# A change to a kernel

A Trainium2 kernel in Tile for eight cores. Each change is traced through the code before it is run; then its result is given, and at the end why.

## The inputs

From the reference program:

~~~python
kernel_name = 'mk_decoder_postln_d1_seqx_r4_a7bde1'
~~~

The reference program's inputs, by name, type and shape, before any split over the cores:

~~~text
x: bfloat16 [16, 100, 256]
ctx_1024: bfloat16 [16, 361, 256]
L0_attn_Wq: bfloat16 [256, 256]
L0_attn_bq: bfloat16 [256]
L0_attn_Wk: bfloat16 [256, 256]
L0_attn_bk: bfloat16 [256]
L0_attn_Wv: bfloat16 [256, 256]
L0_attn_bv: bfloat16 [256]
L0_attn_Wo: bfloat16 [256, 256]
L0_attn_bo: bfloat16 [256]
L0_attn_Wd: bfloat16 [64, 64]
L0_attn_bd: bfloat16 [64]
L0_attn_Wg: bfloat16 [64, 256]
L0_attn_bg: bfloat16 [64]
L0_attn_Wgp: bfloat16 [256, 64]
L0_attn_bgp: bfloat16 [256]
L0_xattn_Wq: bfloat16 [256, 256]
L0_xattn_bq: bfloat16 [256]
L0_xattn_Wkv: bfloat16 [256, 512]
L0_xattn_bkv: bfloat16 [512]
L0_xattn_Wout: bfloat16 [256, 256]
L0_xattn_bout: bfloat16 [256]
L0_ffn_W_r: bfloat16 [256, 256]
L0_ffn_W_k: bfloat16 [256, 256]
L0_ffn_W_v: bfloat16 [256, 256]
L0_ffn_mu_r: bfloat16 [256]
L0_ffn_mu_k: bfloat16 [256]
~~~

## The kernel

This version passes the check below.

~~~python
import contextlib
import concourse.bass as bass
from concourse import mybir
F = mybir.dt.float32
B = mybir.dt.bfloat16
A = mybir.AluOpType
AF = mybir.ActivationFunctionType
AX = mybir.AxisListType
T = 100
D = 256
LC = 361
CH = (128, 128, 105)
EPS = 1e-5
def input_shard_spec():
    mesh = ("core_a", "core_b", "hbm")
    return {"x": (mesh, None, None), "ctx_1024": (mesh, None, None)}
def kernel(tc, ins, outs):
    nc = tc.nc
    out = outs[0]
    V, S, PE, G = nc.vector, nc.scalar, nc.tensor, nc.gpsimd
    with contextlib.ExitStack() as stack:
        sb = stack.enter_context(tc.sbuf_pool(name="sb", bufs=1))
        wk = stack.enter_context(tc.sbuf_pool(name="wk", bufs=2))
        ps = stack.enter_context(tc.psum_pool(name="ps", bufs=8))
        stack.enter_context(nc.allow_low_precision("bf16 operands"))
        stack.enter_context(nc.allow_non_contiguous_dma("small vectors"))
        def bank(shape, dt=F):
            return ps.tile(shape, dt, name="bank", tag="bank")
        ident = sb.tile([128, 128], B, name="ident")
        ones = sb.tile([128, 200], B, name="ones")
        ind = sb.tile([128, 8], F, name="ind")
        zrow = sb.tile([1, 272], B, name="zrow")
        nhalf = sb.tile([128, 1], F, name="nhalf")
        par = sb.tile([128, 2], F, name="par")
        warm = sb.tile([1, 1], F, name="warm")
        x = sb.tile([T, 2, D], B, name="x")
        wq = sb.tile([128, 2, D], B, name="wq")
        wkk = sb.tile([128, 2, D], B, name="wkk")
        brows = sb.tile([1, 4, D], B, name="brows")
        NR = 6
        rows = sb.tile([NR, D], B, name="rows")
        R_BV, R_MUR, R_MUK, R_BGP, R_BD, R_BG = range(NR)
        bdw = sb.tile([128, 128], B, name="bdw")
        wg = sb.tile([64, D], B, name="wg")
        wgp = sb.tile([128, 2, 64], B, name="wgp")
        bkv2 = sb.tile([2, D], B, name="bkv2")
        wkv = sb.tile([128, 2, 2 * D], B, name="wkv")
        wxq = sb.tile([128, 2, D], B, name="wxq")
        wxo = sb.tile([128, 2, D], B, name="wxo")
        ctxT = sb.tile([128, 2, 736], B, name="ctxT")
        ctxt2 = sb.tile([128, 2, 16], B, name="ctxt2")
        v = sb.tile([T, 2, 8, 33], B, name="v")
        vaug = sb.tile([128, 2, 3, 16, 17], B, name="vaug")
        x2T = [sb.tile([128, 2, 128], B, name=f"x2T{b}") for b in range(2)]
        ptT = {(b, c): sb.tile([T, 432], B, name=f"ptT{b}{c}") for b in range(2) for c in range(2)}
        pT = [sb.tile([128, 3, 4, 432], B, name=f"pT{b}") for b in range(2)]
        qx = {(c, b): sb.tile([128, 416], B, name=f"qx{c}{b}") for c in range(2) for b in range(2)}
        xT = sb.tile([128, 2, 2, T], B, name="xT")
        wqT = sb.tile([128, 2, D], B, name="wqT")
        wkT = sb.tile([128, 2, D], B, name="wkT")
        kT = sb.tile([128, 2, 2, T], B, name="kT")
        BIAS = ("L0_attn_bq", "L0_attn_bo", "L0_xattn_bout", "L0_xattn_bq")
        sg = {}
        def row(r, key, n=D, off=0):
            nc.gpsimd.dma_start(out=rows[r : r + 1, off : off + n], in_=ins[key][:].unsqueeze(0))
        def wT(key):
            t = sb.tile([128, 2, D], B, name=key + "_T")
            nc.sync.dma_start_transpose(out=t[:], in_=ins[key][:, :])
            return t
        stack.enter_context(tc.manual_schedule())
        nc.sync.dma_start(out=x[:], in_=ins["x"].rearrange("b s d -> s b d"))
        nc.scalar.dma_start(out=wq[:], in_=ins["L0_attn_Wq"].rearrange("(c p) i -> p c i", p=128))
        nc.sync.dma_start(out=wkk[:], in_=ins["L0_attn_Wk"].rearrange("(c p) i -> p c i", p=128))
        nc.gpsimd.dma_start(out=brows[:, 0, :], in_=ins[BIAS[0]][:].unsqueeze(0))
        V.memset(ones[:], 1.0)
        V.memset(ident[:], 1.0)
        G.affine_select(out=ident[:], in_=ident[:], pattern=[[1, 128]], compare_op=A.is_equal,
                        fill=0.0, base=0, channel_multiplier=-1)
        V.memset(ind[:], 1.0)
        G.affine_select(out=ind[:], in_=ind[:], pattern=[[-16, 8]], compare_op=A.is_ge,
                        fill=0.0, base=0, channel_multiplier=1)
        G.affine_select(out=ind[:], in_=ind[:], pattern=[[16, 8]], compare_op=A.is_ge,
                        fill=0.0, base=15, channel_multiplier=-1)
        V.memset(rows[:], 0.0)
        V.memset(nhalf[:], -0.5)
        V.memset(bdw[:], 0.0)
        for b in range(2):
            for c in range(2):
                V.memset(qx[c, b][:], 0.0)
        V.tensor_reduce(out=par[:], in_=ind[:].rearrange("p (j t) -> p t j", t=2), axis=AX.X, op=A.add)
        V.memset(v[:, :, :, 32:33], 1.0)
        wvT = wT("L0_attn_Wv")
        ctxf = ins["ctx_1024"].rearrange("b s d -> (b s) d")
        nc.sync.dma_start_transpose(out=ctxT[:, :, 0:720], in_=ctxf[0:720, :])
        nc.sync.dma_start_transpose(out=ctxt2[:], in_=ctxf[706:722, :])
        woT = wT("L0_attn_Wo")
        wrT = wT("L0_ffn_W_r")
        wfkT = wT("L0_ffn_W_k")
        wfvT = wT("L0_ffn_W_v")
        nc.scalar.dma_start(out=wkv[:], in_=ins["L0_xattn_Wkv"].rearrange("(c p) o -> p c o", p=128))
        S.activation(out=warm[:], in_=nhalf[0:1], func=AF.Exp)
        nc.gpsimd.dma_start(out=wg[:], in_=ins["L0_attn_Wg"][:, :])
        nc.gpsimd.dma_start(out=wgp[:], in_=ins["L0_attn_Wgp"].rearrange("(c p) i -> p c i", p=128))
        row(R_BG, "L0_attn_bg", 64)
        row(R_BGP, "L0_attn_bgp")
        row(R_BD, "L0_attn_bd", 64)
        row(R_BD, "L0_attn_bd", 64, 64)
        row(R_BV, "L0_attn_bv")
        row(R_MUR, "L0_ffn_mu_r")
        row(R_MUK, "L0_ffn_mu_k")
        nc.gpsimd.dma_start(out=bdw[0:64, 0:64], in_=ins["L0_attn_Wd"][:, :])
        nc.gpsimd.dma_start(out=bdw[64:128, 64:128], in_=ins["L0_attn_Wd"][:, :])
        for i in range(1, 4):
            nc.gpsimd.dma_start(out=brows[:, i, :], in_=ins[BIAS[i]][:].unsqueeze(0))
        nc.gpsimd.dma_start(out=bkv2[:], in_=ins["L0_xattn_bkv"].rearrange("(a b) -> a b", a=2))
        for b in range(2):
            for c in range(2):
                G.memset(ptT[b, c][:, 400:432], 0.0)
        G.memset(vaug[:, :, :, :, 16:17], 1.0)
        G.memset(zrow[:], 0.0)
        for b in range(2):
            G.memset(pT[b][:, :, :, 400:432], 0.0)
            G.memset(x2T[b][:, :, 0:1], 0.0)
        qp, kp = {}, {}
        def qbias(co):
            qp[co] = bank([128, 2, T])
            PE.matmul(out=qp[co][:].rearrange("p b q -> p (b q)"), lhsT=brows[0:1, 0, 128 * co : 128 * co + 128],
                      rhs=ones[0:1, 0:200], start=True, stop=False)
        def qproj(co):
            for ci in range(2):
                PE.matmul(out=qp[co][:], lhsT=wqT[:, ci, 128 * co : 128 * co + 128], rhs=xT[:, ci], start=False, stop=ci == 1)
        def kproj(co):
            kp[co] = bank([128, 2, T])
            for ci in range(2):
                PE.matmul(out=kp[co][:], lhsT=wkT[:, ci, 128 * co : 128 * co + 128], rhs=xT[:, ci], start=ci == 0, stop=ci == 1)
        def qxcopy(co, b, eng):
            for j in range(4):
                r = slice(32 * j, 32 * j + 32)
                eng(out=qx[co, b][r, T * j : T * j + T], in_=qp[co][r, b, :])
        pt = bank([128, 200])
        for i in range(11):
            PE.matmul(out=pt[:], lhsT=ones[:, 0:128], rhs=ones[:, 0:200], start=True, stop=True)
        pt = bank([128, 2, 2, T], B)
        for c in range(2):
            for b in range(2):
                PE.transpose(out=pt[:, c, b, :], in_=x[:, b, 128 * c : 128 * c + 128], identity=ident[0:T, 0:T])
        V.tensor_copy(out=xT[:], in_=pt[:])
        qbias(0)
        qbias(1)
        for src, dst, eng, pt in ((wq, wqT, S.copy, bank([128, 2, D], B)), (wkk, wkT, V.tensor_copy, bank([128, 2, D], B))):
            for ci in range(2):
                for co in range(2):
                    PE.transpose(out=pt[:, ci, 128 * co : 128 * co + 128],
                                 in_=src[:, co, 128 * ci : 128 * ci + 128], identity=ident[:])
            eng(out=dst[:], in_=pt[:])
        nc.scalar.dma_start(out=wxq[:], in_=ins["L0_xattn_Wq"].rearrange("(c p) o -> p c o", p=128))
        nc.scalar.dma_start(out=wxo[:], in_=ins["L0_xattn_Wout"].rearrange("(c p) o -> p c o", p=128))
        sg = {}
        pl = {}
        def scores(b, c):
            p = bank([128, 3, T])
            for t in range(3):
                PE.matmul(out=p[:, t, :], lhsT=qx[c, b][:, 128 * t : 128 * t + 128], rhs=kT[:, c, b, :], start=True, stop=True)
            s = sb.tile([128, 3, T], F, name=f"s{b}{c}")
            S.copy(out=s[:], in_=p[:])
            sg[b, c] = [s[:, t, :] for t in range(3)]
        def scores_left():
            p = bank([128, T])
            for b in range(2):
                for c in range(2):
                    r = 32 * (2 * b + c)
                    PE.matmul(out=p[r : r + 32, :], lhsT=qx[c, b][:, 384:416], rhs=kT[:, c, b, :],
                              start=True, stop=True, tile_position=(0, r))
            s = sb.tile([128, T], F, name="sl")
            S.copy(out=s[:], in_=p[:])
            sg["l"] = [s[:]]
        qproj(0)
        kproj(0)
        qproj(1)
        kproj(1)
        qxcopy(0, 0, S.copy)
        V.tensor_copy(out=kT[:, 0], in_=kp[0][:])
        V.tensor_copy(out=kT[:, 1], in_=kp[1][:])
        scores(0, 0)
        qxcopy(1, 0, V.tensor_copy)
        qxcopy(0, 1, S.copy)
        scores(0, 1)
        qxcopy(1, 1, S.copy)
        scores_left()
        scale = 32 ** -0.5
        def topk_softmax(key):
            s = sg[key]
            n = len(s)
            nm = f"{key}".replace("(", "").replace(")", "").replace(", ", "")
            m8 = sb.tile([128, n, 8], F, name="m8" + nm)
            ng = sb.tile([128, n], F, name="ng" + nm)
            e = sb.tile([128, n, T], B, name="e" + nm)
            r = sb.tile([128, n, T], F, name="r" + nm)
            m8b = sb.tile([128, n, 8], F, name="m8b" + nm)
            p = sb.tile([128, n, T], B, name="p" + nm)
            pl[key] = p
            for t in range(n):
                V.max(out=m8[:, t, :], in_=s[t])
                yield
            V.tensor_scalar(out=ng[:], in0=m8[:, :, 0], scalar1=-scale, scalar2=None, op0=A.mult)
            for t in range(n):
                S.activation(out=e[:, t, :], in_=s[t], func=AF.Exp, bias=ng[:, t : t + 1], scale=scale)
            yield
            for t in range(n + 1):
                if t < n:
                    V.match_replace(out=r[:, t, :], in_to_replace=m8[:, t, :], in_values=s[t], imm_value=-3e38)
                    yield
                if t > 0:
                    V.max(out=m8b[:, t - 1, :], in_=r[:, t - 1, :])
                    yield
            for t in range(n):
                V.scalar_tensor_tensor(out=p[:, t, :], in0=s[t], scalar=m8b[:, t, 1:2], in1=e[:, t, :],
                                       op0=A.is_ge, op1=A.mult)
                yield
        def run(g, n=None):
            for _ in range(1000 if n is None else n):
                if next(g, run) is run:
                    return
        def vproj():
            vp = bank([T, 2, 8, 32])
            for b in range(2):
                for ci in range(2):
                    PE.matmul(out=vp[:, b].rearrange("k h d -> k (h d)"), lhsT=xT[:, ci, b, :], rhs=wvT[:, ci, :],
                              start=ci == 0, stop=ci == 1)
            S.copy(out=v[:, :, :, 0:32], in_=vp[:])
        woe = [None, None]
        brow = [None, None]
        ii32 = sb.tile([128, 128], B, name="bdmi")
        cols = sb.tile([128, 2, NR], F, name="cols")
        xm = sb.tile([128, 2, 2], B, name="xm")
        wgT = sb.tile([128, 2, 64], B, name="wgT")
        wgpT = sb.tile([64, 2, 128], B, name="wgpT")
        g = sb.tile([128, 2, 2], F, name="g")
        gd = sb.tile([128, 2, 2], B, name="gd")
        bvc = sb.tile([128, 2], B, name="bvc")
        def gate_a():
            pt = bank([128, 128], B)
            for c in range(2):
                PE.transpose(out=pt[:, 64 * c : 64 * c + 64], in_=wg[:, 128 * c : 128 * c + 128], identity=ident[0:64, 0:64])
            S.copy(out=wgT[:].rearrange("p c i -> p (c i)"), in_=pt[:])
            pt = bank([64, 2, 128], B)
            for c in range(2):
                PE.transpose(out=pt[:, c, :], in_=wgp[:, c, :], identity=ident[:])
            S.copy(out=wgpT[:].rearrange("p c i -> p (c i)"), in_=pt[:].rearrange("p c i -> p (c i)"))
            pm = bank([128, 2, 2])
            for c in range(2):
                for b in range(2):
                    PE.matmul(out=pm[:, c, b : b + 1], lhsT=x[:, b, 128 * c : 128 * c + 128], rhs=ones[0:T, 0:1],
                              start=True, stop=True)
            V.tensor_scalar(out=xm[:], in0=pm[:], scalar1=1.0 / T, scalar2=None, op0=A.mult)
        def gate_b():
            pt = bank([128, 2, NR], B)
            for c in range(2):
                PE.transpose(out=pt[:, c, :], in_=rows[:, 128 * c : 128 * c + 128], identity=ident[0:NR, 0:NR])
            S.copy(out=cols[:], in_=pt[:])
            ph = bank([64, 2])
            for c in range(2):
                PE.matmul(out=ph[:], lhsT=wgT[:, c, :], rhs=xm[:, c, :], start=c == 0, stop=c == 1)
            hb = sb.tile([64, 1], F, name="hb")
            G.tensor_scalar(out=hb[:], in0=cols[0:64, 0, R_BG : R_BG + 1], scalar1=0.5, scalar2=None, op0=A.mult)
            th = sb.tile([64, 2], F, name="th")
            S.activation(out=th[:], in_=ph[:], func=AF.Tanh, bias=hb[:], scale=0.5)
            sg_ = sb.tile([64, 2], B, name="sgm")
            G.tensor_scalar(out=sg_[:], in0=th[:], scalar1=0.5, scalar2=0.5, op0=A.mult, op1=A.add)
            G.tensor_tensor(out=ii32[:], in0=bdw[:], in1=ident[:], op=A.subtract)
            G.tensor_copy(out=bvc[:], in_=cols[:, :, R_BV])
            return sg_
        def gate_c(sg_):
            pg = bank([128, 2, 2])
            for c in range(2):
                PE.matmul(out=pg[:, c, :], lhsT=wgpT[:, c, :], rhs=sg_[:], start=True, stop=True)
            for c in range(2):
                V.tensor_scalar(out=g[:, c, :], in0=pg[:, c, :], scalar1=cols[:, c, R_BGP : R_BGP + 1], scalar2=None, op0=A.add)
            G.tensor_scalar(out=gd[:], in0=g[:], scalar1=cols[:, 0, R_BD : R_BD + 1], scalar2=None, op0=A.mult)
        def gate_d(b):
            gw = sb.tile([128, 2, D], B, name=f"gw{b}")
            pw = bank([128, 2, D])
            for c in range(2):
                S.activation(out=gw[:, c, :], in_=woT[:, c, :], func=AF.Copy, scale=g[:, c, b : b + 1])
            for c in range(2):
                PE.matmul(out=pw[:, c, :], lhsT=ident[:], rhs=woT[:, c, :], start=True, stop=False)
                PE.matmul(out=pw[:, c, :], lhsT=ii32[:], rhs=gw[:, c, :], start=False, stop=True)
            w = sb.tile([128, 2, D], B, name=f"woe{b}")
            S.copy(out=w[:], in_=pw[:])
            woe[b] = w
            pb = bank([1, D])
            PE.matmul(out=pb[:], lhsT=ones[0:1, 0:1], rhs=brows[:, 1, :], start=True, stop=False)
            for c in range(2):
                PE.matmul(out=pb[:], lhsT=gd[:, c, b : b + 1], rhs=woT[:, c, :], start=False, stop=False)
            for c in range(2):
                PE.matmul(out=pb[:], lhsT=bvc[:, c : c + 1], rhs=w[:, c, :], start=False, stop=c == 1)
            br = sb.tile([1, D], B, name=f"brow{b}")
            S.copy(out=br[:], in_=pb[:])
            brow[b] = br
        kxT = sb.tile([128, 2, 2, 384], B, name="kxT")
        xbrow = sb.tile([1, D], B, name="xbrow")
        wvx = wkv[:].rearrange("p c (o s) -> p c s o", s=2)
        def context_k(b):
            for hf in range(2):
                p = bank([128, LC])
                for ci in range(2):
                    PE.matmul(out=p[:], lhsT=wvx[:, ci, 0, 128 * hf : 128 * hf + 128],
                              rhs=ctxT[:, ci, LC * b : LC * b + LC], start=ci == 0, stop=ci == 1)
                S.copy(out=kxT[:, hf, b, 0:LC], in_=p[:])
        def context_v(b):
            for ch in range(3):
                n = CH[ch]
                p = bank([n, 16, 16])
                for ci in range(2):
                    PE.matmul(out=p[:].rearrange("k h d -> k (h d)"),
                              lhsT=ctxT[:, ci, LC * b + 128 * ch : LC * b + 128 * ch + n],
                              rhs=wvx[:, ci, 1, :], start=ci == 0, stop=ci == 1)
                S.copy(out=vaug[0:n, b, ch, :, 0:16], in_=p[:])
        def context_b():
            pt = bank([128, 2], B)
            PE.transpose(out=pt[:], in_=bkv2[:].rearrange("a (o s) -> a s o", s=2)[:, 1, :], identity=ident[0:2, 0:2])
            xbv = sb.tile([128, 2], B, name="xbv")
            S.copy(out=xbv[:], in_=pt[:])
            pb = bank([1, D])
            PE.matmul(out=pb[:], lhsT=ones[0:1, 0:1], rhs=brows[:, 2, :], start=True, stop=False)
            for c in range(2):
                PE.matmul(out=pb[:], lhsT=xbv[:, c : c + 1], rhs=wxo[:, c, :], start=False, stop=c == 1)
            S.copy(out=xbrow[:], in_=pb[:])
        wr2 = sb.tile([128, 2, 2, D], B, name="wr2")
        wk2 = sb.tile([128, 2, 2, D], B, name="wk2")
        wv5 = sb.tile([128, 2, D], B, name="wv5")
        def ffn_weights():
            om = sb.tile([128, 2, 2], F, name="om")
            G.tensor_scalar(out=om[:], in0=cols[:, :, R_MUR : R_MUK + 1], scalar1=-1.0, scalar2=1.0, op0=A.mult, op1=A.add)
            for i, (src, dst) in enumerate(((wrT, wr2), (wfkT, wk2))):
                for c in range(2):
                    V.tensor_scalar(out=dst[:, 0, c, :], in0=src[:, c, :], scalar1=cols[:, c, R_MUR + i : R_MUR + i + 1],
                                    scalar2=None, op0=A.mult)
                    yield
                    V.tensor_scalar(out=dst[:, 1, c, :], in0=src[:, c, :], scalar1=om[:, c, i : i + 1],
                                    scalar2=None, op0=A.mult)
                    yield
            V.tensor_scalar(out=wv5[:], in0=wfvT[:], scalar1=0.5, scalar2=None, op0=A.mult)
            yield
        def transposed(b, xn, dst, eng):
            pt = bank([128, 2, T], B)
            for c in range(2):
                PE.transpose(out=pt[:, c, :], in_=xn[:, 128 * c : 128 * c + 128], identity=ident[0:T, 0:T])
            eng(out=dst, in_=pt[:])
        def layernorm_a(y, nm):
            st = wk.tile([T, 6], F, name="st" + nm)
            V.bn_stats(out=st[:], in_=y)
            mv = wk.tile([T, 2], F, name="mv" + nm)
            V.bn_aggr(out=mv[:], in_=st[:])
            ve = wk.tile([T, 1], F, name="ve" + nm)
            V.tensor_scalar(out=ve[:], in0=mv[:, 1:2], scalar1=EPS, scalar2=None, op0=A.add)
            rs = wk.tile([T, 1], F, name="rs" + nm)
            G.tensor_tensor(out=rs[:], in0=ve[:], in1=nhalf[0:T], op=A.pow)
            return y, mv, rs
        def layernorm_b(ln, dst):
            y, mv, rs = ln
            V.tensor_scalar(out=dst, in0=y, scalar1=mv[:, 0:1], scalar2=rs[:], op0=A.subtract, op1=A.mult)
        def project_a(b, xres, bias):
            y = bank([T, D])
            PE.matmul(out=y[:], lhsT=ones[0:1, 0:T], rhs=bias[:], start=True, stop=False)
            for c in range(2):
                PE.matmul(out=y[:, 128 * c : 128 * c + 128], lhsT=xres[:, c, :], rhs=ident[:], start=False, stop=False)
            return y
        def project_b(y, aT, w):
            for c in range(2):
                PE.matmul(out=y[:], lhsT=aT[:, c, :], rhs=w[:, c, :], start=False, stop=c == 1)
        def self_t(b, c, t0, t1):
            pt = bank([T, 416], B)
            for t in range(t0, t1):
                if t < 3:
                    PE.transpose(out=pt[:, 128 * t : 128 * t + 128], in_=pl[b, c][:, t, :], identity=ident[:])
                else:
                    r = 32 * (2 * b + c)
                    PE.transpose(out=pt[:, 384:416], in_=pl["l"][r : r + 32, 0, :], identity=ident[r : r + 32, r : r + 32],
                                 tile_position=(r, 0))
            a, z = 128 * t0, min(128 * t1, 400)
            S.copy(out=ptT[b, c][:, a:z], in_=pt[:, a:z])
        def self_pv(b, c):
            u = bank([128, 4, 33])
            for j in range(4):
                PE.matmul(out=u[:, j, :], lhsT=ptT[b, c][:, T * j : T * j + 128], rhs=v[:, b, 4 * c + j, :], start=True, stop=True)
            return u
        def normalized(u, nh, d, an):
            rd = wk.tile([T, nh, 1], F, name=f"rd{d}")
            V.reciprocal(out=rd[:], in_=u[0:T, :, d : d + 1])
            V.tensor_tensor(out=an, in0=u[0:T, :, 0:d], in1=rd[:].to_broadcast([T, nh, d]), op=A.mult)
        def cross_q(b, x1T):
            qp = bank([128, 2, T])
            for hf in range(2):
                PE.matmul(out=qp[:, hf, :], lhsT=brows[0:1, 3, 128 * hf : 128 * hf + 128], rhs=ones[0:1, 0:T], start=True, stop=False)
                for ci in range(2):
                    PE.matmul(out=qp[:, hf, :], lhsT=wxq[:, ci, 128 * hf : 128 * hf + 128], rhs=x1T[:, ci, :],
                              start=False, stop=ci == 1)
            qe = sb.tile([128, 2, 2, T], B, name=f"qe{b}")
            V.tensor_scalar(out=qe[:, 0], in0=qp[:], scalar1=par[:, 0:1], scalar2=None, op0=A.mult)
            S.activation(out=qe[:, 1], in_=qp[:], func=AF.Copy, scale=par[:, 1:2])
            return qe
        def cross_scores(b, qe, ch):
            n = CH[ch]
            for j in range(4):
                r = slice(32 * j, 32 * j + 32)
                p = bank([128, 2, 2, T])
                for hf in range(2):
                    PE.matmul(out=p[0:n, hf], lhsT=kxT[r, hf, b, 128 * ch : 128 * ch + n],
                              rhs=qe[r, :, hf, :], start=True, stop=True, tile_position=(32 * j, 0))
                S.activation(out=pT[b][0:n, ch, j, 0:400], in_=p[0:n].rearrange("k a t q -> k (a t q)"), func=AF.Exp, scale=0.25)
        def cross_pv(b, u, ch):
            n = CH[ch]
            if ch == 0:
                PE.matmul(out=u[:].rearrange("q h d -> q (h d)"), lhsT=zrow[0:1, 0:128], rhs=zrow[0:1, 0:272], start=True, stop=False)
            for j in range(4):
                for hf in range(2):
                    for pr in range(2):
                        h = 8 * hf + 2 * j + pr
                        o = 200 * hf + 100 * pr
                        PE.matmul(out=u[:, h, :], lhsT=pT[b][0:n, ch, j, o : o + 128], rhs=vaug[0:n, b, ch, h, :],
                                  start=False, stop=ch == 2 and h == 15)
        mine = sb.tile([T, 2, D], B, name="mine")
        x1, x1T, x2, y3 = {}, {}, {}, {}
        order = ((0, 0), (0, 1), "l", (1, 0), (1, 1))
        tk = {k: topk_softmax(k) for k in order}
        filler = [tk[1, 0], tk[1, 1], ffn_weights()]
        def fill(n):
            while n and filler:
                if next(filler[0], fill) is fill:
                    filler.pop(0)
                else:
                    n -= 1
        def self_chain(b, gap):
            an = wk.tile([T, 2, 4, 32], B, name="an8")
            aT = wk.tile([128, 2, T], B, name="aT8")
            for c in range(2):
                self_t(b, c, 0, 2)
                self_t(b, c, 2, 4)
                u = self_pv(b, c)
                gap(3)
                normalized(u, 4, 32, an[:, c])
                pa = bank([128, T], B)
                PE.transpose(out=pa[:], in_=an[:, c].rearrange("q h d -> q (h d)"), identity=ident[0:T, 0:T])
                S.copy(out=aT[:, c, :], in_=pa[:])
            y = project_a(b, xT[:, :, b, :], brow[b])
            project_b(y, aT, woe[b])
            gap(3)
            ln = layernorm_a(y[:], f"a{b}")
            gap(4)
            x1[b] = sb.tile([T, D], B, name=f"x1{b}")
            layernorm_b(ln, x1[b][:])
            x1T[b] = sb.tile([128, 2, T], B, name=f"x1T{b}")
            transposed(b, x1[b], x1T[b][:], S.copy)
            gap(5)
        def cross_tail(b, u, gap):
            an = wk.tile([T, 16, 16], B, name="an16")
            aT = wk.tile([128, 2, T], B, name="aT16")
            normalized(u, 16, 16, an[:])
            transposed(b, an[:].rearrange("q h d -> q (h d)"), aT[:], V.tensor_copy)
            y = project_a(b, x1T[b], xbrow)
            project_b(y, aT, wxo)
            ln = layernorm_a(y[:], f"b{b}")
            x2[b] = sb.tile([T, D], B, name=f"x2{b}")
            layernorm_b(ln, x2[b][:])
        def ffn(b):
            t = x2T[b]
            transposed(b, x2[b], t[:, :, 1 : T + 1], V.tensor_copy)
            kp = bank([128, 2, T])
            for co in range(2):
                for i in range(4):
                    c, sh = i % 2, i // 2
                    PE.matmul(out=kp[:, co, :], lhsT=wk2[:, sh, c, 128 * co : 128 * co + 128],
                              rhs=t[:, c, 1 - sh : T + 1 - sh], start=i == 0, stop=i == 3)
            kr = wk.tile([128, 2, T], B, name=f"kr{b}")
            S.activation(out=kr[:], in_=kp[:], func=AF.Relu)
            rp = bank([T, D])
            for i in range(4):
                c, sh = i % 2, i // 2
                PE.matmul(out=rp[:], lhsT=t[:, c, 1 - sh : T + 1 - sh], rhs=wr2[:, sh, c, :], start=i == 0, stop=i == 3)
            ks = wk.tile([128, 2, T], B, name=f"ks{b}")
            V.tensor_tensor(out=ks[:], in0=kr[:], in1=kr[:], op=A.mult)
            vp = bank([T, D])
            for c in range(2):
                PE.matmul(out=vp[:], lhsT=ks[:, c, :], rhs=wv5[:, c, :], start=c == 0, stop=c == 1)
            th = wk.tile([T, D], F, name=f"thr{b}")
            S.activation(out=th[:], in_=rp[:], func=AF.Tanh, scale=0.5)
            z = wk.tile([T, D], F, name=f"z{b}")
            V.scalar_tensor_tensor(out=z[:], in0=th[:], scalar=1.0, in1=vp[:], op0=A.add, op1=A.mult)
            y = wk.tile([T, D], F, name=f"y3{b}")
            V.tensor_tensor(out=y[:], in0=z[:], in1=x2[b][:], op=A.add)
            layernorm_b(layernorm_a(y[:], f"c{b}"), mine[:, b, :])
        run(tk[0, 0], 4)
        scores(1, 0)
        scores(1, 1)
        vproj()
        gate_a()
        run(tk[0, 0], 6)
        run(tk["l"], 2)
        run(tk[0, 1], 4)
        run(tk[0, 0])
        sgm = gate_b()
        run(tk["l"], 2)
        run(tk[0, 1], 6)
        gate_c(sgm)
        context_k(0)
        run(tk["l"])
        run(tk[0, 1])
        gate_d(0)
        context_v(0)
        self_chain(0, fill)
        gate_d(1)
        qe0 = cross_q(0, x1T[0])
        fill(1)
        cross_scores(0, qe0, 0)
        V.tensor_copy(out=ctxT[:, :, 720:722], in_=ctxt2[:, :, 14:16])
        u0 = bank([128, 16, 17])
        cross_scores(0, qe0, 1)
        cross_pv(0, u0, 0)
        context_k(1)
        cross_scores(0, qe0, 2)
        cross_pv(0, u0, 1)
        context_b()
        cross_pv(0, u0, 2)
        fill(100)
        context_v(1)
        self_chain(1, lambda n: None)
        cross_tail(0, u0, None)
        qe1 = cross_q(1, x1T[1])
        cross_scores(1, qe1, 0)
        u1 = bank([128, 16, 17])
        cross_scores(1, qe1, 1)
        cross_pv(1, u1, 0)
        cross_scores(1, qe1, 2)
        cross_pv(1, u1, 1)
        ffn(0)
        cross_pv(1, u1, 2)
        big = sb.tile([T, 8, 2, D], B, name="big")
        cc = stack.enter_context(tc.collective(replica_groups=[list(range(8))], shared_outs=[big[:]], sems=2))
        cross_tail(1, u1, None)
        ffn(1)
        for b in range(2):
            inc = cc.remote_dma_broadcast_einops(big[:, :, b, :], mine[:, b, :], remote_sem=cc.sems[b], repeat="R p f -> S p R f")
            cc.wait_inc(cc.sems[b], inc, acquire=[big[:, :, b, :]])
            nc.sync.dma_start(out=out.rearrange("(r b) s d -> b s r d", b=2)[b], in_=big[:, :, b, :])
~~~

## The check

Each version is built for the chip and then run in the instruction-level simulator with its race detector on. The run must end, and the outputs must be finite and agree with the reference within bounds. A version can fail by a data race, a semaphore race, a deadlock, NaN or inf, wrong values, a read of memory that it has not written, or a refusal by the build. The simulator fills memory that was never written with NaN and refuses most reads of bytes that still belong to an earlier tile. Tile gives a tile its slot at its first write; tiles of one tag take their slots in the order in which the code first writes them, while other ready work may be reordered; a deadlock over slots is found when the kernel is built.

## Change 1, to the kernel above

~~~diff
--- before.py
+++ after.py
@@ -137,9 +137,6 @@
             for j in range(4):
                 r = slice(32 * j, 32 * j + 32)
                 eng(out=qx[co, b][r, T * j : T * j + T], in_=qp[co][r, b, :])
-        pt = bank([128, 200])
-        for i in range(11):
-            PE.matmul(out=pt[:], lhsT=ones[:, 0:128], rhs=ones[:, 0:200], start=True, stop=True)
         pt = bank([128, 2, 2, T], B)
         for c in range(2):
             for b in range(2):
@@ -147,12 +144,15 @@
         V.tensor_copy(out=xT[:], in_=pt[:])
         qbias(0)
         qbias(1)
-        for src, dst, eng, pt in ((wq, wqT, S.copy, bank([128, 2, D], B)), (wkk, wkT, V.tensor_copy, bank([128, 2, D], B))):
+        def wtrans(src, dst, co, eng):
+            pt = bank([128, 2, 128], B)
             for ci in range(2):
-                for co in range(2):
-                    PE.transpose(out=pt[:, ci, 128 * co : 128 * co + 128],
-                                 in_=src[:, co, 128 * ci : 128 * ci + 128], identity=ident[:])
-            eng(out=dst[:], in_=pt[:])
+                PE.transpose(out=pt[:, ci, :], in_=src[:, co, 128 * ci : 128 * ci + 128], identity=ident[:])
+            eng(out=dst[:, :, 128 * co : 128 * co + 128], in_=pt[:])
+        wtrans(wq, wqT, 0, S.copy)
+        wtrans(wkk, wkT, 0, V.tensor_copy)
+        wtrans(wq, wqT, 1, S.copy)
+        wtrans(wkk, wkT, 1, V.tensor_copy)
         nc.scalar.dma_start(out=wxq[:], in_=ins["L0_xattn_Wq"].rearrange("(c p) o -> p c o", p=128))
         nc.scalar.dma_start(out=wxo[:], in_=ins["L0_xattn_Wout"].rearrange("(c p) o -> p c o", p=128))
         sg = {}
@@ -252,7 +252,7 @@
                 for b in range(2):
                     PE.matmul(out=pm[:, c, b : b + 1], lhsT=x[:, b, 128 * c : 128 * c + 128], rhs=ones[0:T, 0:1],
                               start=True, stop=True)
-            V.tensor_scalar(out=xm[:], in0=pm[:], scalar1=1.0 / T, scalar2=None, op0=A.mult)
+            S.activation(out=xm[:], in_=pm[:], func=AF.Copy, scale=1.0 / T)
         def gate_b():
             pt = bank([128, 2, NR], B)
             for c in range(2):
@@ -369,7 +369,7 @@
         def project_b(y, aT, w):
             for c in range(2):
                 PE.matmul(out=y[:], lhsT=aT[:, c, :], rhs=w[:, c, :], start=False, stop=c == 1)
-        def self_t(b, c, t0, t1):
+        def self_t(b, c, t0, t1, eng):
             pt = bank([T, 416], B)
             for t in range(t0, t1):
                 if t < 3:
@@ -379,7 +379,7 @@
                     PE.transpose(out=pt[:, 384:416], in_=pl["l"][r : r + 32, 0, :], identity=ident[r : r + 32, r : r + 32],
                                  tile_position=(r, 0))
             a, z = 128 * t0, min(128 * t1, 400)
-            S.copy(out=ptT[b, c][:, a:z], in_=pt[:, a:z])
+            eng(out=ptT[b, c][:, a:z], in_=pt[:, a:z])
         def self_pv(b, c):
             u = bank([128, 4, 33])
             for j in range(4):
@@ -398,7 +398,10 @@
                               start=False, stop=ci == 1)
             qe = sb.tile([128, 2, 2, T], B, name=f"qe{b}")
             V.tensor_scalar(out=qe[:, 0], in0=qp[:], scalar1=par[:, 0:1], scalar2=None, op0=A.mult)
-            S.activation(out=qe[:, 1], in_=qp[:], func=AF.Copy, scale=par[:, 1:2])
+            if b == 0:
+                S.activation(out=qe[:, 1], in_=qp[:], func=AF.Copy, scale=par[:, 1:2])
+            else:
+                V.tensor_scalar(out=qe[:, 1], in0=qp[:], scalar1=par[:, 1:2], scalar2=None, op0=A.mult)
             return qe
         def cross_scores(b, qe, ch):
             n = CH[ch]
@@ -422,37 +425,20 @@
                                   start=False, stop=ch == 2 and h == 15)
         mine = sb.tile([T, 2, D], B, name="mine")
         x1, x1T, x2, y3 = {}, {}, {}, {}
-        order = ((0, 0), (0, 1), "l", (1, 0), (1, 1))
-        tk = {k: topk_softmax(k) for k in order}
-        filler = [tk[1, 0], tk[1, 1], ffn_weights()]
+        tk = {k: topk_softmax(k) for k in ((0, 0), (0, 1), "l")}
         def fill(n):
             while n and filler:
                 if next(filler[0], fill) is fill:
                     filler.pop(0)
                 else:
                     n -= 1
-        def self_chain(b, gap):
-            an = wk.tile([T, 2, 4, 32], B, name="an8")
-            aT = wk.tile([128, 2, T], B, name="aT8")
-            for c in range(2):
-                self_t(b, c, 0, 2)
-                self_t(b, c, 2, 4)
-                u = self_pv(b, c)
-                gap(3)
-                normalized(u, 4, 32, an[:, c])
-                pa = bank([128, T], B)
-                PE.transpose(out=pa[:], in_=an[:, c].rearrange("q h d -> q (h d)"), identity=ident[0:T, 0:T])
-                S.copy(out=aT[:, c, :], in_=pa[:])
-            y = project_a(b, xT[:, :, b, :], brow[b])
-            project_b(y, aT, woe[b])
-            gap(3)
-            ln = layernorm_a(y[:], f"a{b}")
-            gap(4)
-            x1[b] = sb.tile([T, D], B, name=f"x1{b}")
-            layernorm_b(ln, x1[b][:])
-            x1T[b] = sb.tile([128, 2, T], B, name=f"x1T{b}")
-            transposed(b, x1[b], x1T[b][:], S.copy)
-            gap(5)
+        an8 = [sb.tile([T, 2, 4, 32], B, name=f"an8{b}") for b in range(2)]
+        aT8 = [sb.tile([128, 2, T], B, name=f"aT8{b}") for b in range(2)]
+        def self_n(b, c, u, eng):
+            normalized(u, 4, 32, an8[b][:, c])
+            pa = bank([128, T], B)
+            PE.transpose(out=pa[:], in_=an8[b][:, c].rearrange("q h d -> q (h d)"), identity=ident[0:T, 0:T])
+            eng(out=aT8[b][:, c, :], in_=pa[:])
         def cross_tail(b, u, gap):
             an = wk.tile([T, 16, 16], B, name="an16")
             aT = wk.tile([128, 2, T], B, name="aT16")
@@ -473,7 +459,10 @@
                     PE.matmul(out=kp[:, co, :], lhsT=wk2[:, sh, c, 128 * co : 128 * co + 128],
                               rhs=t[:, c, 1 - sh : T + 1 - sh], start=i == 0, stop=i == 3)
             kr = wk.tile([128, 2, T], B, name=f"kr{b}")
-            S.activation(out=kr[:], in_=kp[:], func=AF.Relu)
+            if b == 0:
+                V.tensor_scalar(out=kr[:], in0=kp[:], scalar1=0.0, scalar2=None, op0=A.max)
+            else:
+                S.activation(out=kr[:], in_=kp[:], func=AF.Relu)
             rp = bank([T, D])
             for i in range(4):
                 c, sh = i % 2, i // 2
@@ -491,43 +480,76 @@
             V.tensor_tensor(out=y[:], in0=z[:], in1=x2[b][:], op=A.add)
             layernorm_b(layernorm_a(y[:], f"c{b}"), mine[:, b, :])
         run(tk[0, 0], 4)
-        scores(1, 0)
-        scores(1, 1)
         vproj()
         gate_a()
         run(tk[0, 0], 6)
         run(tk["l"], 2)
         run(tk[0, 1], 4)
+        context_k(0)
         run(tk[0, 0])
         sgm = gate_b()
+        self_t(0, 0, 0, 3, S.copy)
         run(tk["l"], 2)
         run(tk[0, 1], 6)
+        scores(1, 0)
+        scores(1, 1)
+        tk[1, 0], tk[1, 1] = topk_softmax((1, 0)), topk_softmax((1, 1))
+        filler = [tk[1, 0], tk[1, 1], ffn_weights()]
         gate_c(sgm)
-        context_k(0)
         run(tk["l"])
+        self_t(0, 0, 3, 4, S.copy)
+        context_v(0)
+        u = self_pv(0, 0)
         run(tk[0, 1])
+        self_t(0, 1, 0, 2, S.copy)
+        self_n(0, 0, u, S.copy)
+        self_t(0, 1, 2, 4, S.copy)
         gate_d(0)
-        context_v(0)
-        self_chain(0, fill)
+        u = self_pv(0, 1)
+        fill(3)
+        y = project_a(0, xT[:, :, 0, :], brow[0])
+        self_n(0, 1, u, S.copy)
+        project_b(y, aT8[0], woe[0])
         gate_d(1)
+        fill(4)
+        ln = layernorm_a(y[:], "a0")
+        V.tensor_copy(out=ctxT[:, :, 720:722], in_=ctxt2[:, :, 14:16])
+        context_k(1)
+        fill(5)
+        x1[0] = sb.tile([T, D], B, name="x10")
+        layernorm_b(ln, x1[0][:])
+        x1T[0] = sb.tile([128, 2, T], B, name="x1T0")
+        transposed(0, x1[0], x1T[0][:], S.copy)
+        fill(4)
         qe0 = cross_q(0, x1T[0])
-        fill(1)
+        context_v(1)
         cross_scores(0, qe0, 0)
-        V.tensor_copy(out=ctxT[:, :, 720:722], in_=ctxt2[:, :, 14:16])
+        fill(100)
+        self_t(1, 0, 0, 3, V.tensor_copy)
+        self_t(1, 0, 3, 4, V.tensor_copy)
+        cross_scores(0, qe0, 1)
+        self_t(1, 1, 0, 3, V.tensor_copy)
+        self_t(1, 1, 3, 4, V.tensor_copy)
         u0 = bank([128, 16, 17])
-        cross_scores(0, qe0, 1)
         cross_pv(0, u0, 0)
-        context_k(1)
+        ua = self_pv(1, 0)
         cross_scores(0, qe0, 2)
+        ub = self_pv(1, 1)
+        self_n(1, 0, ua, V.tensor_copy)
+        self_n(1, 1, ub, V.tensor_copy)
+        y = project_a(1, xT[:, :, 1, :], brow[1])
+        project_b(y, aT8[1], woe[1])
         cross_pv(0, u0, 1)
+        ln = layernorm_a(y[:], "a1")
         context_b()
+        x1[1] = sb.tile([T, D], B, name="x11")
+        layernorm_b(ln, x1[1][:])
+        x1T[1] = sb.tile([128, 2, T], B, name="x1T1")
+        transposed(1, x1[1], x1T[1][:], V.tensor_copy)
         cross_pv(0, u0, 2)
-        fill(100)
-        context_v(1)
-        self_chain(1, lambda n: None)
-        cross_tail(0, u0, None)
         qe1 = cross_q(1, x1T[1])
         cross_scores(1, qe1, 0)
+        cross_tail(0, u0, None)
         u1 = bank([128, 16, 17])
         cross_scores(1, qe1, 1)
         cross_pv(1, u1, 0)
~~~

### Trace

1. Hunks in order.
 - The eleven warm-up matmuls on `ones` and their bank go.
 - The `wq`/`wkk` transposes become four `wtrans` calls, each with its own `bank([128, 2, 128], B)`.
 - `xm` is written by `S.activation` with Copy.
 - `self_t` takes an `eng`.
 - For b=1, `qe[:, 1]` comes from `V.tensor_scalar`.
 - `order` and `self_chain` go. `tk` holds three keys. `an8`/`aT8` become `sb` tiles per b, and `self_n` is new.
 - For b=0, `kr` comes from a Vector max.
 - The main sequence is reordered: `context_k`, `context_v`, `scores(1, *)`, `gate_d`, the self chains and `cross_tail(0, ...)` all move.

2. Warm-up removal. Does anything read that bank or rely on its bits? `pt` is rebound on the next line, so nothing reads it. Its matmuls end before `qbias`, whose `start=True` covers all 200 columns of `qp`. The Trainium skill says `first_mm` clears the bank's bits on the written quadrants, so stale bits do not reach the later `start=False` matmuls. `ones` is still filled by `V.memset`. Closed.

3. `wtrans` indices. With co=0 and ci=1 the transpose reads `src[:, 0, 128:256]` into `pt[:, 1, :]`, and the copy puts that in `dst[:, 1, 0:128]`. The old code put it in `pt[:, 1, 0:128]` and copied the whole. With co=1, ci=0, `src[:, 1, 0:128]` reaches `dst[:, 0, 128:256]`, also as before. Four calls cover both halves of both weights. Each bank takes 2×128×2 = 512 bytes, read fully after two unit-step, even-length writes. `qproj(0)` comes after all four. The mapping is the same.

4. Engine legality of new operands.
 - `xm`: ScalarE reads fp32 PSUM, scales by an immediate 0.01 and writes bf16 SBUF.
 - `kr`: VectorE max with immediate 0.0, one PSUM tensor input, bf16 SBUF out; equal to Relu.
 - `qe[:, 1]`: one PSUM tensor plus the [128,1] fp32 pointer `par[:, 1:2]`, the form the neighbouring `qe[:, 0]` uses with column 0.
 - `self_t`, `self_n` and `transposed` with `V.tensor_copy`: bf16 PSUM reads into SBUF.
No GpSimd operation gains a PSUM operand, and no narrow ScalarE or VectorE write goes into PSUM.

5. `self_t` ranges: are unwritten PSUM columns copied?
 - (0,3): t=0..2 write 0:384; a=0, z=min(384,400)=384.
 - (3,4): t=3 writes 384:416; a=384, z=min(512,400)=400.
 - (0,2): writes 0:256, copies 0:256.
 - (2,4): writes 256:416, copies 256:400.
Each copy stays within its own bank's writes. `ptT` 400:432 is zeroed by `G.memset`, so the j=3 read of `ptT` at 300:428 is covered.

6. Who writes `pl` and `sg` before the reads? `self_t(0, 0, 0, 3)` follows `run(tk[0, 0])`, which exhausts that generator. `self_t(0, 0, 3, 4)` needs `pl["l"]`, and `run(tk["l"])` stands above it. `self_t(0, 1, ...)` follows `run(tk[0, 1])`. Keys (1,0) and (1,1) are created after `scores(1, 0)` and `scores(1, 1)`; the generator body reads `sg[key]` only on its first `next`.

7. Is the filler drained before `self_t(1, 0, 0, 3, ...)`? One generator with n=3 yields 3 + 1 + 6 + 3 = 13. Two give 26, and `ffn_weights` gives 9, so 35 in all. Fills of 3, 4, 5 and 4 take 16; `fill(100)` takes the other 19 and pops every generator. It stands before the first `self_t(1, ...)`. `filler` is assigned before the first `fill(3)`, so the closure finds it. `ffn_weights` reads `cols`, written in `gate_b` earlier. Closed.

8. Context data. `context_k(0)` and `context_v(0)` read columns 0:361 of `ctxT`, inside the DMA's 0:720. b=1 reads 361:722, and its last two columns come from `V.tensor_copy(out=ctxT[:, :, 720:722], in_=ctxt2[:, :, 14:16])`, which now stands just above `context_k(1)`. `ctxt2` begins at row 706, so 14:16 are rows 720 and 721. `context_v(1)` comes later. All three chunks of `vaug` for b=1 precede `cross_pv(1, u1, 0)`. `vaug`'s ones column and the `pT` padding are memset early.

9. Self chain data. `u = self_pv(0, 0)` follows both `ptT[0, 0]` copies and `vproj`. The name `u` is rebound only after `self_n(0, 0, u, ...)` has been traced. `project_a(0, ..., brow[0])` follows `gate_d(0)`, and `project_b(y, aT8[0], woe[0])` follows both `self_n(0, *)`. For b=1, `gate_d(1)` is much earlier and both `self_n(1, *)` precede `project_b`. `ln` for "a0" is consumed before "a1" rebinds it, and `wk` names differ by suffix. `x1T[0]` is read by `cross_tail(0)` later and has its own tile. `xbrow` comes from `context_b`, ahead of `cross_tail(0, ...)`.

10. Does interleaving spoil accumulation? `y` for b=0 is opened by `project_a`, then `self_n(0, 1)` transposes into another bank, then `project_b` continues. For b=1, `cross_pv(0, u0, 1)` follows `project_b`. `u0` stays open across other groups, but live tiles never share a bank, so no other group's `first_mm` clears its bits. The zero matmul on `zrow` covers all 272 columns first.

11. PSUM slots: can a first write wait on a later reader? Early on, `qp[0]`, `qp[1]`, `kp[0]` and `kp[1]` make four; the `wtrans` banks are read at once. Around `fill(3)`, live are `u` and then `y`, plus transients. In the busiest later part `u0`, `ua` and `ub` are held; the Exp reads of the four `cross_scores` banks are traced just before `ub`. Later `u0` and `y` are held with two `context_b` banks. During `cross_scores(1, qe1, 0)` only `u0` is held; during `ffn(0)` it is `u1` with `kp`, `rp` and `vp`. Could strict rotation over eight banks bite `u0`? The passing code already kept `u0` across more than eight later banks (scores, context, self chain), so freed slots are reused. Never more than eight are held, and each release precedes in program order the write that needs it.

12. Cross-engine cycles. The `rs` power on GpSimd waits for `ve`, and `om` on GpSimd precedes the Vector scalings; each consumer is written after its producer, so the queues admit no cycle. The tail with the collective, `mine` and `big` is untouched. `an8`/`aT8` replace two-buffer `wk` tiles of equal size, so space is unchanged.

13. Weighing. No step leaves a fault. The riskiest new access is the split (3,4) copy of a bank whose first 384 columns are never written; `a, z = 128 * t0, min(128 * t1, 400)` limits it to 384:400. The next is `self_t(1, ...)` reading `pl`, closed by `fill(100)`. A clean run is expected.

Verdict before the run: it passes the check (chance of passing: 88 in 100).

### Result

The version passed the check.

## Why change 1 passed

A near version read memory that it had not written, or went out of bounds:

~~~text
concourse.bass_interp.WorkerFailure: Worker process crashed during simulation: 1 (exit code 1), 2 (exit code 1), 3 (exit code 1), 4 (exit code 1), 5 (exit code 1), 6 (exit code 1), 7 (exit code 1), 8 (exit code 1)
Worker 1 raised RuntimeError: Attempt to read data for sbuf tensor ctxT_122 (id: 25) accessed memory that's partially uninitialized
(The other workers' errors are in this exception's `raised`, and on stderr.)
~~~

From that version to this one:

~~~diff
--- before.py
+++ after.py
@@ -514,4 +514,5 @@
         fill(4)
         ln = layernorm_a(y[:], "a0")
+        V.tensor_copy(out=ctxT[:, :, 720:722], in_=ctxt2[:, :, 14:16])
         context_k(1)
         fill(5)
~~~

The easiest place to break was the moved second-batch context work. `nc.sync.dma_start_transpose(out=ctxT[:, :, 0:720], in_=ctxf[0:720, :])` leaves columns 720 and 721 unwritten. `context_k(1)` reads `ctxT[:, ci, LC * b : LC * b + LC]` with `LC = 361`, that is 361:722, which needs both. Only `V.tensor_copy(out=ctxT[:, :, 720:722], in_=ctxt2[:, :, 14:16])` supplies them; `ctxt2` holds rows 706 to 721, so 14:16 are rows 720 and 721.

In the starting kernel that copy stood before `context_k(1)` too, further down the sequence. The change moves both up, and the version passes because the copy still comes first.

The near version lacks the copy at this place, and that line is the only printed difference. Its run stopped with `sbuf tensor ctxT_122` "partially uninitialized", which fits a read of 361:722 when only 0:720 was filled. The message names the tensor but not the instruction; the reader is likely a matmul of `context_k(1)`.

The deciding rule comes from the stated check: memory never written may as a rule not be read. Dependency tracking can order a read only behind a writer that the code traces before it.

On a chip. No chip run of this version is shown, and a pass in the simulator leaves that open.

The trace in hindsight. The forecast was right. Step 8 decided it: it gives the reads as 361:722, the DMA as 0:720, and names the copy just above `context_k(1)`. Recounted: 13 yields per three-tile generator, 9 for `ffn_weights`, 35 in all, 16 spent before `fill(100)`, 19 left, as step 7 has it. Step 13 ranks the (3,4) split copy and `fill(100)` as the riskiest and leaves out the `ctxT` tail, the place where the near version failed. Step 11 closes its rotation question partly on what the passing code did; the pass settles that open doubt for the build and the simulator.

To carry over. When a reordering moves a reader of a buffer that is filled in pieces, count the reader's last index against each writer, and check that the small tail copy still stands before the moved reader.
